# A change to a kernel

A Trainium2 kernel in raw Bass for eight cores. Each change is traced through the code before it is run; then its result is given, and at the end why.

## The inputs

From the reference program:

~~~python
kernel_name = 'mk_seq_postln_d1_jaxref_2048_4cf0e2'
def setup_inputs(seed: int = 0):
    np.random.seed(seed)
    _w = jnp.asarray
    def _L0_attn_setup():
        import jax, jax.numpy as jnp
        import numpy as np
        DIM = 2048
        H = 16
        KV = 4
        D = DIM // H
        G = H // KV
        ROPE_MAX = 2048
        def _rope_cache():
            inv_freq = 1.0 / 10000.0 ** (jnp.arange(0, D, 2, dtype=jnp.float32) / D)
            t = jnp.arange(ROPE_MAX, dtype=jnp.float32)
            freqs = jnp.einsum('i,j->ij', t, inv_freq)
            emb = jnp.concatenate([freqs, freqs], axis=-1)
            return (jnp.cos(emb)[None, None], jnp.sin(emb)[None, None])
        def _rotate_half(x):
            x1, x2 = jnp.split(x, 2, axis=-1)
            return jnp.concatenate([-x2, x1], axis=-1)
        key = jax.random.key(seed)
        ks = jax.random.split(key, 9)
        s = 0.02
        return {'x': jax.random.normal(ks[0], (2, 2048, DIM), dtype=jnp.float32), 'wq': jax.random.normal(ks[1], (DIM, DIM), dtype=jnp.float32) * s, 'bq': jax.random.normal(ks[2], (DIM,), dtype=jnp.float32) * s, 'wk': jax.random.normal(ks[3], (D * KV, DIM), dtype=jnp.float32) * s, 'bk': jax.random.normal(ks[4], (D * KV,), dtype=jnp.float32) * s, 'wv': jax.random.normal(ks[5], (D * KV, DIM), dtype=jnp.float32) * s, 'bv': jax.random.normal(ks[6], (D * KV,), dtype=jnp.float32) * s, 'wo': jax.random.normal(ks[7], (DIM, DIM), dtype=jnp.float32) * s, 'bo': jax.random.normal(ks[8], (DIM,), dtype=jnp.float32) * s}
    _L0_attn_in = _L0_attn_setup()
    def _L0_ffn_setup():
        import jax, jax.numpy as jnp
        import numpy as np
        QMAX = 127.0
        EPS = 1e-08
        def _quant_dequant(v, axis):
            scale = jnp.max(jnp.abs(v), axis=axis, keepdims=True) / QMAX
            scale = jnp.maximum(scale, EPS)
            q = jnp.clip(jnp.round(v / scale), -QMAX, QMAX)
            return q * scale
        def _ste(v, axis):
            return v + jax.lax.stop_gradient(_quant_dequant(v, axis) - v)
        key = jax.random.key(seed)
        k1, k2, k3 = jax.random.split(key, 3)
        H, I = (2048, 5632)
        x = jax.random.normal(k1, (4, 2048, H), dtype=jnp.float32)
        w_gate_up = jax.random.normal(k2, (2 * I, H), dtype=jnp.float32) * H ** (-0.5)
        w_down = jax.random.normal(k3, (H, I), dtype=jnp.float32) * I ** (-0.5)
        return {'x': x, 'w_gate_up': w_gate_up, 'w_down': w_down}
    _L0_ffn_in = _L0_ffn_setup()
    _d = {
        "L0_attn_x": _L0_attn_in["x"],
        "L0_attn_wq": _L0_attn_in["wq"],
        "L0_attn_bq": _L0_attn_in["bq"],
        "L0_attn_wk": _L0_attn_in["wk"],
        "L0_attn_bk": _L0_attn_in["bk"],
        "L0_attn_wv": _L0_attn_in["wv"],
        "L0_attn_bv": _L0_attn_in["bv"],
        "L0_attn_wo": _L0_attn_in["wo"],
        "L0_attn_bo": _L0_attn_in["bo"],
        "L0_ffn_w_gate_up": _L0_ffn_in["w_gate_up"],
        "L0_ffn_w_down": _L0_ffn_in["w_down"],
    }
    _x0 = _d["L0_attn_x"]
    _d["L0_attn_x"] = jax.random.normal(jax.random.fold_in(jax.random.key(seed), 1), (4, 4096, 2048), dtype=_x0.dtype)
    del _x0
    return _d
~~~

## The kernel

This version passes the check below. Parts that the changes do not touch are left out, as marked.

~~~python
import contextlib
import numpy as np
import ml_dtypes
import concourse.bass as bass
import concourse.mybir as mybir
from concourse.bass_utils import run_bass_kernel_spmd
F32 = mybir.dt.float32
BF16 = mybir.dt.bfloat16
F16 = mybir.dt.float16
I32 = mybir.dt.int32
AF = mybir.ActivationFunctionType
ALU = mybir.AluOpType
AX = mybir.AxisListType
BF = ml_dtypes.bfloat16
class Cfg:
    def __init__(self):
        self.S, self.C, self.I, self.H, self.KV, self.TG = (4096, 2048, 5632,
                                                            16, 4, 1024)
        self.T = self.S // 2
        self.D = 128
        self.NC = self.C // 128
        self.NS = self.S // 128
# ... lines 23 to 28 left out
def host_consts(cfg):
    D, H, G, TG = cfg.D, cfg.H, cfg.G, cfg.TG
    half = D // 2
    inv_freq = 1.0 / 10000.0 ** (np.arange(0, D, 2, dtype=np.float64) / D)
    rts = np.zeros((D, H, D), dtype=np.float64)
    for h in range(H):
# ... lines 35 to 37 left out
        R = np.diag(cos)
# ... lines 39 to 49 left out
def host_beta(cfg, core_half):
    NG, NS, T = cfg.NG, cfg.NS, cfg.T
    beta = np.zeros((128, NG * NS), dtype=np.float32)
    for g in range(NG):
        for j in range(NS):
            if j >= NS // 2:
                beta[:, g * NS + j] = float(core_half)
            elif j < g * cfg.NMIX:
                beta[:, g * NS + j] = 1.0
    return beta
class Sem:
    __slots__ = ("h", "n", "name", "log_seen")
    def __init__(self, es, nc, name):
        self.h = es.enter_context(nc.semaphore(name))
        self.n = 0
        self.name = name
        self.log_seen = 0
    def will(self, k=1):
        self.n += k
        assert self.n < 2 ** 31
        return self.n
class Prog:
    ENGS = ("sync", "tensor", "vector", "scalar", "gpsimd")
    def __init__(self):
        self.ops = {e: [] for e in self.ENGS}
    def op(self, eng, meth, *args, waits=(), inc=None, **kw):
        tot = None
        if inc is not None:
            tot = inc[0].will(inc[1])
        self.ops[eng].append((meth, args, kw, tuple(waits), inc))
        return tot
    def wait(self, eng, sem, val):
        if val > 0:
            self.ops[eng].append(("__wait__", (sem, val), {}, (), None))
    def sem_inc(self, eng, sem, k=1):
        tot = sem.will(k)
        self.ops[eng].append(("__inc__", (sem, k), {}, (), None))
        return tot
# ... lines 88 to 113 left out
    def _fx(fix, s, v):
        if fix is None:
            return v
        m = fix.get(s.name)
        return v if m is None else m["map"].get(v, v)
def _build(cfg, collect=None, fix=None):
    nc = bass.Bass("TRN2", target_bir_lowering=False)
    S, T, C, I, H, KV, HD, TG = (cfg.S, cfg.T, cfg.C, cfg.I, cfg.H, cfg.KV,
# ... lines 122 to 124 left out
    KVD = KV * HD
# ... lines 126 to 150 left out
    P = Prog()
    es = contextlib.ExitStack()
    with es:
        _s = lambda nm: Sem(es, nc, nm)
        pe, ve, ac, gp, bar = (_s("pe"), _s("ve"), _s("ac"), _s("gp"),
                               _s("bar"))
        def V(meth, *a, w=(), **k):
            return (ve, P.op("vector", meth, *a, waits=w, inc=(ve, 1), **k))
        def A(out, in_, func, w=(), **k):
            k.setdefault("bias", 0.0)
            k.setdefault("scale", 1.0)
            return (ac, P.op("scalar", "activation", out, in_, func, waits=w,
                             inc=(ac, 1), **k))
        def M(meth, *a, w=(), last=False, **k):
            n = P.op("tensor", meth, *a, waits=w,
                     inc=(pe, 1) if last else None, **k)
            return (pe, n) if last else None
        def GO(meth, *a, w=(), **k):
            return (gp, P.op("gpsimd", meth, *a, waits=w, inc=(gp, 1), **k))
        def D(sem, out, in_, w=()):
            return (sem, P.op("sync", "dma_start", out=out, in_=in_, waits=w,
                              inc=(sem, 16)))
        def GD(sem, out, in_, w=()):
            return (sem, P.op("gpsimd", "dma_start", out=out, in_=in_,
                              waits=w, inc=(sem, 16)))
        def barrier():
            for eng in Prog.ENGS:
                P.sem_inc(eng, bar, 1)
            t = bar.n
            for eng in Prog.ENGS:
                P.wait(eng, bar, t)
        def bcast3(ap, n):
            return bass.AP(ap.tensor, ap.offset,
                           [[ap.ap[0][0], 128], [0, n], [1, ap.ap[-1][1]]])
        BASE = 16512
        R2 = 65536
        CO = 131072
        R3 = CO + 4960
        def at(name, off, cols, dtp):
            return nc.alloc_sbuf_tensor_at(name, [128, cols], dtp,
                                           offset=BASE + off)
        co = [CO]
        def const(name, cols, dtp, size):
            t = at(name, co[0], cols, dtp)
            co[0] += (cols * size + 31) // 32 * 32
            assert co[0] <= R3
            return t
# ... lines 198 to 221 left out
        pS = [nc.alloc_psum_tensor(f"pS{i}", [128, 1024], F32)
              for i in range(2)]
        pV = nc.alloc_psum_tensor("pV", [128, 1024], F32)
        pM = nc.alloc_psum_tensor("pM", [128, 1024], F32)
        half = lambda t, i: t[:, i * 512:(i + 1) * 512]
# ... lines 227 to 265 left out
        hst = [at(f"hst{i}", R3 + 68608 + i * 2048, 512, F32)
               for i in range(4)]
# ... lines 268 to 293 left out
        def stage(src, cast_eng, dst, w=()):
            nonlocal sc_n
            i = sc_n % 3
            sc_n += 1
            ld = D(lst[i], stg[i][:], src,
                   w=[st_free[i]] if i in st_free else ())
            if cast_eng == "v":
                t = V("tensor_copy", dst, stg[i][:], w=[ld] + list(w))
            else:
                t = A(dst, stg[i][:], AF.Identity, w=[ld] + list(w))
            st_free[i] = t
            return t
        hblk = [4, 5, 6, 7, 0, 1, 2, 3]
        x_t, wk_t, wv_t, kv_done = {}, {}, {}, {}
        def load_x(o, cc):
            x_t[o, cc] = stage(
                xb_d[hblk[o], cc], "v",
                xo[:, (o % 4) * 8192 + cc * 2048:
                   (o % 4) * 8192 + (cc + 1) * 2048],
                w=[kv_done[o - 4]] if o >= 4 else ())
# ... lines 314 to 331 left out
        n_id = D(ldr, idf16[:], idh_d)
        wq_ld, wq_free = {}, {}
        def load_wq(n):
            if n < NG * H:
                wq_ld[n] = GD(lwq[n % 2], wqb[n % 2][:], wq_d[n % H],
                              w=[wq_free[n - 2]] if n >= 2 else
                              [kv_done[7] if n else kv_done[1]])
        banks = [half(pS[0], 0), half(pS[0], 1), half(pS[1], 0),
                 half(pS[1], 1), half(pV, 0), half(pV, 1)]
        bfree = [[] for _ in range(6)]
        bn = 0
        m_free = {0: [], 1: []}
# ... lines 344 to 346 left out
        def xs(o, c, a, b):
            s = (o % 4) * 8192 + c * 512
            return xo[:, s + a:s + b]
# ... lines 350 to 362 left out
        def v_mm(o, tt, b, cs):
            tok = None
            for c in cs:
                w = []
                if c % 4 == 0:
                    w = [x_t[o, c // 4], wv_t[c // 4]]
                if c == 0:
                    w += bfree[b]
                tok = M("matmul", banks[b], xs(o, c, tt * 128, tt * 128 + 128),
                        wvb[:, c * KVD:(c + 1) * KVD], start=(c == 0),
                        stop=(c == NC - 1), w=w, last=(c == NC - 1))
            return tok
        def k_ev(o, kv, b, tok):
            ks = k_fm[:, kv * S + hblk[o] * 512:kv * S + (hblk[o] + 1) * 512]
            t = A(ks, banks[b], AF.Identity, bias=bk[:, kv:kv + 1],
                  w=[tok, n_c])
            bfree[b] = [t]
            kq[o, kv] = t
        def k_sq(o, kv):
            i = kv % 2
            ks = k_fm[:, kv * S + hblk[o] * 512:kv * S + (hblk[o] + 1) * 512]
            kq[o, kv] = GO("tensor_tensor", sq[:, i * 512:(i + 1) * 512], ks,
                           ks, ALU.mult, w=[kq[o, kv]] + sq_free[i])
        def k_max(o, kv):
            nonlocal kmx_t
            i = kv % 2
            tok = M("matmul", half(pM, i), onesb[:],
                    sq[:, i * 512:(i + 1) * 512], start=True, stop=True,
                    w=[kq[o, kv], t_ob] + m_free[i], last=True)
            sq_free[i] = [tok]
            kmx_t = V("reduce_max", kmx[:, kv * 8 + o:kv * 8 + o + 1],
                      half(pM, i), axis=AX.X, w=[tok])
            m_free[i] = [kmx_t]
        def v_ev(o, tt, b, tok):
            t = V("tensor_tensor",
                  v_tm[:, (hblk[o] * 4 + tt) * KVD:
                       (hblk[o] * 4 + tt + 1) * KVD],
                  banks[b], bvb[:], ALU.add, w=[tok, n_c])
            bfree[b] = [t]
            return t
# ... lines 403 to 421 left out
        def q_pre(n, th):
            h = n % H
            qs[th] = V("tensor_scalar", qpre[:, th * 512:(th + 1) * 512],
                       half(pM, th), bq[:, h:h + 1], csc[:], ALU.add,
                       ALU.mult, w=[q_h[n, th], n_c, t_sc])
            m_free[th] = [qs[th]]
        def q_rot(n, th):
            h = n % H
            sl = slice(th * 512, (th + 1) * 512)
            tok = M("matmul", half(pM, th), rts[:, h * 128:(h + 1) * 128],
                    qpre[:, sl], start=True, stop=True,
                    w=[qs[th], n_id] + m_free[th], last=True)
            qh_t[n] = V("tensor_copy", qh[n % 2][:, sl], half(pM, th),
                        w=[tok])
            m_free[th] = [qh_t[n]]
            qs[th] = V("tensor_tensor", sq[:, sl], qh[n % 2][:, sl],
                       qh[n % 2][:, sl], ALU.mult, w=[qh_t[n]] + sq_free[th])
        def q_max(n, th):
            tok = M("matmul", half(pM, th), onesb[:],
                    sq[:, th * 512:(th + 1) * 512], start=True, stop=True,
                    w=[qs[th]] + m_free[th], last=True)
            sq_free[th] = [tok]
            qs[th] = V("reduce_max", q2c[:, th:th + 1], half(pM, th),
                       axis=AX.X, w=[tok] + q2_free)
            m_free[th] = [qs[th]]
# ... lines 447 to 546 left out
        NH = NG * H
        NK = NH * NS
# ... lines 549 to 555 left out
        pv_cp, at_st, norm_t = {}, {}, {}
        sat = [_s("sat0"), _s("sat1")]
        def slot(k):
            return pring[:, (k % 12) * TG:(k % 12 + 1) * TG]
# ... lines 560 to 626 left out
        def tree_push(k):
            carry[:] = [tree_l0(k), 0]
            tree_settle()
        def tree_settle():
            lv = carry[1]
            if lv == len(levels):
                levels.append(None)
            if levels[lv] is None:
                levels[lv] = carry[0]
                carry[0] = None
        def tree_merge():
            if carry[0] is None:
                return
            (i, t), lv = carry
            a, ta = levels[lv]
            t = V("tensor_tensor", tree_s[a][:], tree_s[a][:],
                  tree_s[i][:], ALU.add, w=[ta, t])
            pool.append((i, [t]))
            levels[lv] = None
            carry[:] = [(a, t), lv + 1]
            tree_settle()
        def tree_root(n):
            i, t = levels.pop()
            assert all(x is None for x in levels) and carry[0] is None
            levels.clear()
            t = V("tensor_tensor", tree_s[i][:, 0:TG], tree_s[i][:, 0:TG],
                  tree_s[i][:, TG:2 * TG], ALU.add, w=[t])
            root[n] = (i, t)
# ... lines 655 to 659 left out
        def sums(n):
            i, t = root[n]
            ps = pM[0:8, 512:640]
            tok = None
            for c in range(8):
                tok = M("matmul", ps, esel[:, c * 8:(c + 1) * 8],
                        tree_s[i][:, c * 128:(c + 1) * 128], start=(c == 0),
                        stop=(c == 7), w=[t, t_e] + m_free[1] if c == 0 else
                        (), last=(c == 7))
            pool.append((i, [tok]))
            r8 = rr[0:8, (n % 2) * 128:(n % 2 + 1) * 128]
            t = V("reciprocal", r8, ps,
                  w=[tok] + ([rr_st[n - 2]] if n >= 2 else []))
            m_free[1] = [t]
            rr_st[n] = D(srr[n % 2], rrow_d[n % 2], r8,
                         w=[t] + ([rb_ld[n - 2]] if n >= 2 else []))
            row = rrow_d[n % 2]
            rb_ld[n] = D(lrb, rcp[:], bass.AP(row.tensor, row.offset,
                                              [[0, 128], [1, TG]]),
                         w=[rr_st[n]] + ([norm_t[n - 1]] if n else []))
        def norm(n):
            norm_t[n] = V("tensor_tensor", ato[n % 2][:], pvraw[:], rcp[:],
                          ALU.mult, w=[rb_ld[n], pv_cp[n]] +
                          ([at_st[n - 2]] if n >= 2 else []))
            at_st[n] = D(sat[n % 2], at_d[n // H, n % H], ato[n % 2][:],
                         w=[norm_t[n]])
        def pv_copy(n):
            pv_cp[n] = V("tensor_copy", pvraw[:], pV[:],
                         w=[pv_tok[n * NS + NS - 1]] +
                         ([norm_t[n - 1]] if n else []))
        swo = _s("swo")
        wo_pre = []
        def wo_cast(i):
            wo_pre.append(GD(swo, wobf_d[i * 256:(i + 1) * 256, :],
                             wo_d[i * 256:(i + 1) * 256, :]))
# ... lines 695 to 697 left out
        def load_at(tt, w):
            g = tt // 8
            src = at_d[g].rearrange("h p t -> p h t")[
                :, :, (tt % 8) * 128:(tt % 8 + 1) * 128]
            at_ld[tt] = D(lat[tt % 2],
                          ati[tt % 2][:].rearrange("p (h t) -> p h t", t=128),
                          src, w=list(w) + [at_st[g * H + H - 2],
                                            at_st[g * H + H - 1]])
        def q_step(n, j):
            if j >= 23:
                if n + 2 < NH:
                    q_proj(n + 2, j - 23, j - 22)
            elif n + 1 < NH:
                if n == 0 and j < 7:
                    q_proj(1, NC * j // 7, NC * (j + 1) // 7)
                else:
                    q_proj(n + 1, j + 9, j + 10)
        last_l0 = []
        LAG = 3
        scores(0)
        scores(1)
        for k in range(NK):
            n, j = divmod(k, NS)
            exps(k)
            if j == LAG - 1 and n:
                values(k - LAG)
            if k + 2 < NK:
                scores(k + 2)
            if n:
# ... lines 727 to 732 left out
                if j == 22:
                    norm(n - 1)
            if n + 1 < NH:
                if j == 7:
                    q_pre(n + 1, 0)
# ... lines 738 to 749 left out
            q_step(n, j)
            if n == 0 and j == 0:
                load_wq(2)
            if j == 24:
                load_wq(n + 3)
            if 2 <= n < 10 and j == 28:
                wo_cast(n - 2)
            if n == NH - 2 and j == 22:
                wo_ld = D(lwo, wo[:].rearrange("p (c o) -> p c o", o=C),
                          wobf_d.rearrange("(c p) o -> p c o", p=128),
                          w=[q_mm[NH - 1], wo_pre[-1]])
                load_at(0, [q_mm[NH - 2]])
                load_at(1, [q_mm[NH - 1]])
            if k >= LAG and j != LAG - 1:
                values(k - LAG)
            if j % 4 == 3:
# ... lines 766 to 768 left out
        for i in range(LAG):
            values(NK - LAG + i)
        pv_copy(NH - 1)
        for i in range(3):
            tree_merge()
        tree_root(NH - 1)
        pv_end = pv_tok[NK - 1]
        tree_end = last_l0[0]
# ... lines 777 to 780 left out
        n_bo = D(lbo, bob[:], bass.AP(bo_d.tensor, bo_d.offset,
                                      [[0, 128], [1, C]]),
                 w=[pv_end, tree_end])
        xb_t, xt_free, x2_st, x2c_t, qx_t = {}, {}, {}, {}, {}
        q16_rd = {}
        def load_xt(tt):
            if tt < NT:
                ld = D(lxt[tt % 2], xt[tt % 2][:],
                       xown_d[tt * 128:(tt + 1) * 128, :],
                       w=xt_free[tt - 2] if tt >= 2 else [pv_end, tree_end])
                xb_t[tt] = GO("tensor_tensor", xt[tt % 2][:], xt[tt % 2][:],
                              bob[:], ALU.add, w=[ld, n_bo])
        trb = {"n": 0, "ev": [None, None]}
        def transposes(srcs, first):
            b = trb["n"] % 2
            trb["n"] += 1
            ps = half(pM, b).bitcast(F16)
            w = list(first) + ([trb["ev"][b]] if trb["ev"][b] else m_free[b])
            tok = None
            for j, s in enumerate(srcs):
                tok = M("transpose", ps[:, j * 128:(j + 1) * 128], s,
                        idf16[:], w=w if j == 0 else (),
                        last=(j == len(srcs) - 1))
            return b, ps, tok
        wld, quant_t, sc_t, rc_t = {}, {}, {}, {}
        wtr_t, wt_ev, mm_done = {}, {}, {}
        rbuf = lambda r: 0 if r == 1 else r % 4
        qbuf = lambda r: 0 if r == 1 else r % 2
        raw_user = {}
        q_user = {}
        def load_w(r, w=()):
            if r >= 2 * NI:
                return
            b = rbuf(r)
            wl = list(w) + ([quant_t[raw_user[b]]] if b in raw_user else [])
            wld[r] = D(lwr4[b], wraw[b][:], w1_d[r], w=wl)
            raw_user[b] = r
        wmx_t, wmt_t, wsp_t, wsr_t, wr_t, wml_t = {}, {}, {}, {}, {}, {}
        def absmax(r, w=()):
            if r >= 2 * NI:
                return
            wmx_t[r] = V("reduce_max", wmx(r)[:],
                         wraw[rbuf(r)][:].rearrange("p (i k) -> p i k",
                                                    i=128),
                         axis=AX.X, apply_absolute_value=True,
                         w=[wld[r]] + list(w) +
                         ([wmt_t[r - 2]] if r >= 2 else
                          [wmt_t[0]] if r else []))
        def w_scale(r):
            if r >= 2 * NI:
                return
            b = trb["n"] % 2
            trb["n"] += 1
            ps = half(pM, b)[:, 0:128]
            wmt_t[r] = M("transpose", ps, wmx(r)[:], idf32[:],
                         w=[wmx_t[r], n_id] +
                         ([trb["ev"][b]] if trb["ev"][b] else m_free[b]),
                         last=True)
            q = qsc[:, r % 4:r % 4 + 1]
            t = V("reduce_max", q, ps, axis=AX.X, w=[wmt_t[r]])
            trb["ev"][b] = t
            t = V("tensor_scalar", s1a[:, r:r + 1], q, 1.0 / 127.0, 1e-8,
                  ALU.mult, ALU.max, w=[t])
            sc_t[r] = t
            i = r % 4
            col = qsc[:, 4 + i:5 + i]
            rc_t[r] = V("reciprocal", col, s1a[:, r:r + 1],
                        w=[t] + ([wsp_t[r - 4]] if r >= 4 else []))
        def w_spread(r):
            if r >= 2 * NI:
                return
            i = r % 4
            wsp_t[r] = A(wsp(r)[:], onesf32[:], AF.Identity,
                         scale=qsc[:, 4 + i:5 + i],
                         w=[rc_t[r], t_o] +
                         ([wsr_t[r - 2]] if r >= 2 else
                          [wsr_t[0]] if r else []))
        def w_row(r):
            if r >= 2 * NI:
                return
            b = trb["n"] % 2
            trb["n"] += 1
            ps = half(pM, b)[:, 0:128]
            wsr_t[r] = M("transpose", ps, wsp(r)[:], idf32[:],
                         w=[wsp_t[r], n_id] +
                         ([trb["ev"][b]] if trb["ev"][b] else m_free[b]),
                         last=True)
            wr_t[r] = A(wrow(r)[:], ps, AF.Identity,
                        w=[wsr_t[r]] + ([wml_t[r - 2]] if r >= 2 else
                                        [wml_t[0]] if r else []))
            trb["ev"][b] = wr_t[r]
        def quant(r, w=()):
            if r >= 2 * NI:
                return
            b = qbuf(r)
            x = wraw[rbuf(r)][:].rearrange("p (i k) -> p i k", i=128)
            rw = wrow(r)[:]
            wml_t[r] = V("tensor_tensor", x, x,
                         bass.AP(rw.tensor, rw.offset,
                                 [[rw.ap[0][0], 128], [1, 128], [0, NC]]),
                         ALU.mult, w=[wr_t[r], wmx_t[r]])
            wl = list(w) + ([wtr_t[q_user[b]]] if b in q_user else [])
            quant_t[r] = A(wq16[b][:].rearrange("p (k i) -> p k i", i=128),
                           wraw[rbuf(r)][:].rearrange("p (i k) -> p k i",
                                                      i=128),
                           AF.Identity, bias=c1536[:], w=[wml_t[r], t_c] + wl)
            q_user[b] = r
            if r >= 2:
                load_w(r + 4)
        def w_out(r, w=()):
            if r >= 2 * NI:
                return
            p = r // 2
            t = V("tensor_scalar", wT[p % 2][r % 2][:], wq16[qbuf(r)][:],
                  1536.0, None, ALU.subtract,
                  w=[quant_t[r]] + list(w) +
                  ([mm_done[p - 2]] if p >= 2 else []))
            wtr_t[r] = t
            wt_ev[p, r % 2] = t
        xev = {}
        def x_transposes(tt):
            for hf in range(2):
                b, ps, tok = transposes(
                    [q16[tt % 2][:, (hf * 8 + j) * 128:(hf * 8 + j + 1) * 128]
                     for j in range(8)], [qx_t[tt], n_id])
                q16_rd[tt] = tok
                o = xqT[:, hf * 8 * T + tt * 128:]
                dst = bass.AP(o.tensor, o.offset,
                              [[o.ap[0][0], 128], [T, 8], [1, 128]])
                t = V("tensor_scalar", dst,
                      ps.rearrange("p (k c) -> p k c", k=8), 1536.0, None,
                      ALU.subtract, w=[tok])
                trb["ev"][b] = t
                xev[tt] = t
        t_row, sx_t, xc_t = {}, {}, {}
        tr_prev = []
        def x_cols(k, tmp, w):
            for j in range(4):
                c = k * 4 + j
                xc_t[k] = V("tensor_scalar", tmp[:, j * 128:(j + 1) * 128],
                            onesf32[:], sx_all[:, c:c + 1], None, ALU.mult,
                            w=[t_o, sx_t[k * 4 + 3]] + list(w) + tr_prev
                            if j == 0 else ())
        def x_row(k, tmp, ps, wp=()):
            nonlocal tr_prev
            tr = None
            for j in range(4):
                tr = M("transpose", ps[:, j * 128:(j + 1) * 128],
                       tmp[:, j * 128:(j + 1) * 128], idf32[:],
                       w=[xc_t[k], n_id, pv_cp[NH - 1]] + tr_prev + list(wp)
                       if j == 0 else (), last=(j == 3))
            t_row[k] = V("tensor_copy", rowb[:, k * 512:(k + 1) * 512],
                         ps[:, 0:512], w=[tr])
            tr_prev = [tr, t_row[k]]
        lw2 = _s("lw2")
        sp_w2 = _s("sp_w2")
        sp_h4 = [_s(f"sp_h{i}") for i in range(4)]
        w2ld, w2quant_t = {}, {}
        def load_w2(b):
            if b < NC:
                w2ld[b] = D(lw2, w2raw[:], w2_d[b * 128:(b + 1) * 128, :],
                            w=[w2quant_t[b - 1]] if b else [wo_mm])
        y_ev = {}
        rows_tmp = at("rows_tmp", R3 + 18432, 512, F32)
        load_xt(0)
        load_xt(1)
        for tt in range(NT):
            for ob in range(NOB):
                bank = banks[ob]
                tok = None
                w = [at_ld[tt], wo_ld]
                w += [y_ev[tt - 1, ob]] if tt else [e_tok[NK - 1],
                                                   e_tok[NK - 2]]
                for h in range(H):
                    tok = M("matmul", bank, ati[tt % 2][:, h * 128:(h + 1) * 128],
                            wo[:, h * C + ob * 512:h * C + (ob + 1) * 512],
                            start=(h == 0), stop=(h == H - 1),
                            w=w if h == 0 else (), last=(h == H - 1))
                y = xt[tt % 2]
                y_ev[tt, ob] = V("tensor_tensor",
                                 y[:, ob * 512:(ob + 1) * 512], bank,
                                 y[:, ob * 512:(ob + 1) * 512], ALU.add,
                                 w=[tok, xb_t[tt]])
                t = V("bn_stats", bst[:, ob * 6:(ob + 1) * 6],
                      y[:, ob * 512:(ob + 1) * 512], w=[y_ev[tt, ob]])
                if ob == 0 and tt in (10, 13):
                    w_scale(0 if tt == 10 else 1)
                    w_spread(0 if tt == 10 else 1)
                if ob == 0 and tt % 4 == 1 and tt > 1:
                    x_cols(tt // 4 - 1, rows_tmp, [norm_t[NH - 1]])
                if ob == 2:
                    if tt % 4 == 1 and tt > 1:
                        x_row(tt // 4 - 1, rows_tmp, half(pV, 0))
                    if tt == 10:
                        w_row(0)
                    if tt == 11:
                        w_out(0)
                    if tt == 13:
                        w_row(1)
                    if tt == 15:
                        w_out(1, tr_prev)
            wo_mm = tok
            if tt:
                x_transposes(tt - 1)
            if tt + 2 < NT:
                load_at(tt + 2, [wo_mm])
            if tt == NT - 1:
                load_w(2, [wo_mm])
                load_w(3, [wo_mm])
                load_w(4)
                load_w(5, [wo_mm])
# ... lines 992 to 1000 left out
            t = V("reduce_max", lnw[:, 0:1], y[:], axis=AX.X,
                  apply_absolute_value=True, w=[tn])
            sx_t[tt] = V("tensor_scalar", sx_all[:, tt:tt + 1], lnw[:, 0:1],
                         1.0 / 127.0, 1e-8, ALU.mult, ALU.max, w=[t])
# ... lines 1005 to 1009 left out
                         w=[t, tn, t_c] +
                         ([q16_rd[tt - 2]] if tt >= 2 else []))
            x2c_t[tt] = A(x2b[:], y[:], AF.Identity,
                          w=[tn] + ([x2_st[tt - 1]] if tt else []))
            xt_free[tt] = [x2c_t[tt], qx_t[tt]]
            x2_st[tt] = D(sx2, x2_d[tt * 128:(tt + 1) * 128, :], x2b[:],
                          w=[x2c_t[tt]])
            load_xt(tt + 2)
            if tt == 0:
                sums(NH - 1)
            if tt == 1:
                norm(NH - 1)
            if tt == 8:
                load_w(0, [norm_t[NH - 1]])
            if tt == 9:
                absmax(0)
            if tt == 10:
                quant(0)
                load_w(1)
            if tt == 12:
                absmax(1)
            if tt == 13:
                quant(1)
        xr = [xt_free[NT - 2][0], xt_free[NT - 1][0]]
        t_hz = GO("memset", hmax[:], 0.0, w=xr)
        w2rc, w2tr, w2store = {}, {}, {}
        def w2_absmax(b, part):
            q = qsc[:, 8 + part:9 + part]
            HI = I // 2
            t = V("reduce_max", q, w2raw[:, part * HI:(part + 1) * HI],
                  axis=AX.X, apply_absolute_value=True, w=[w2ld[b]])
            if part:
                t = V("tensor_tensor", qsc[:, 10:11], qsc[:, 8:9],
                      qsc[:, 9:10], ALU.max, w=[t])
                t = V("tensor_scalar", s2a[:, b:b + 1], qsc[:, 10:11],
                      1.0 / 127.0, 1e-8, ALU.mult, ALU.max, w=[t])
                w2rc[b] = V("reciprocal", qsc[:, 11:12], s2a[:, b:b + 1],
                            w=[t] + ([w2quant_t[b - 1]] if b else []))
        def w2_quant(b):
            w2quant_t[b] = A(w2q16[:], w2raw[:], AF.Identity, bias=c1536[:],
                             scale=qsc[:, 11:12],
                             w=[w2rc[b], w2ld[b]] +
                             ([w2tr[b - 1]] if b else []))
            load_w2(b + 1)
        def w2_batch(b, j):
            n = min(8, NI - j * 8)
            bk, ps, tok = transposes(
                [w2q16[:, (j * 8 + i) * 128:(j * 8 + i + 1) * 128]
                 for i in range(n)], [w2quant_t[b]])
# ... lines 1059 to 1062 left out
            t = V("tensor_scalar", w2Ts[:, j * 1024:j * 1024 + n * 128],
                  ps[:, 0:n * 128], 1536.0, None, ALU.subtract, w=w)
            trb["ev"][bk] = t
            if j == (NI - 1) // 8:
                w2store[b] = D(sp_w2, w2T_d[b], w2Ts[:], w=[t])
        NST = 4 * NI
# ... lines 1069 to 1078 left out
        ab_t = {}
        pGU = [pS[0], pS[1], pV]
        def finish_h(s):
            p, k = steps[s]
            stt_t[s] = V("scalar_tensor_tensor", hst[s % 4][:],
                         pGU[s % 3][:, 512:1024],
                         s1a[:, 2 * p + 1:2 * p + 2], sg[s % 2][:], ALU.mult,
                         ALU.mult,
                         w=[silu_t[s], sc_t[2 * p + 1]] +
                         ([hs_t[s - 4], hmo[s - 4]] if s >= 4 else
                          tr_prev + [q16_rd[NT - 1], x2_st[NT - 1]]))
            hs_t[s] = D(sp_h4[s % 4],
                        h_d[k * 4:k * 4 + 4, :, p * 128:(p + 1) * 128]
                        .rearrange("q p t -> p q t"),
                        hst[s % 4][:].rearrange("p (q t) -> p q t", t=128),
                        w=[stt_t[s]])
            ab_t[s] = A(hab[s % 2][:], hst[s % 4][:], AF.Abs,
                        w=[stt_t[s]] + ([hmo[s - 2]] if s >= 2 else []))
        def h_max(s):
            k = steps[s][1]
            hm_t[k] = V("tensor_tensor", hmax[:, k * 512:(k + 1) * 512],
                        hab[s % 2][:], hmax[:, k * 512:(k + 1) * 512],
                        ALU.max, w=[ab_t[s], hm_t.get(k, t_hz)])
            hmo[s] = hm_t[k]
        HI2 = NI // 2
        HW = HI2 * 128
        MAGIC = 12582912.0
# ... lines 1106 to 1123 left out
        s2row = at("s2row", R3 + 68608, C, F32)
        pY = [banks[b] for b in (4, 5, 0, 1, 2, 3)]
        pX = [half(pM, 0), half(pM, 1)]
        seq = [(tg, ob, hf) for tg in range(NT // 4) for ob in range(NOB)
               for hf in range(2)]
        sl_ld, sl_free = {}, {}
        def load_slab(n, w=()):
            if n >= len(seq):
                return
            _, ob, hf = seq[n]
            w = list(w) + ([sl_free[n - 3]] if n >= 3 else [])
            for b in range(4):
                sl_ld[n] = D(lsl[n % 3],
                             slab[n % 3][:, b * HW:(b + 1) * HW],
                             w2T_d[ob * 4 + b][:, hf * HW:(hf + 1) * HW],
                             w=w if b == 0 else ())
# ... lines 1140 to 1142 left out
        def load_h(n, w=()):
            if n >= 2 * NT:
                return
            tt, hf = hseq[n]
            hr_ld[n] = D(lhr[n % 2], hraw[n % 2][:],
                         h_d[tt][:, hf * HW:(hf + 1) * HW],
                         w=list(w) + ([hr_free[n - 2]] if n >= 2 else []))
# ... lines 1150 to 1154 left out
        def h_scale(g4):
            px = pX[0]
            tk = None
            for j in range(4):
                tt = g4 * 4 + j
                tk = M("transpose", px[:, j * 128:(j + 1) * 128],
                       hmax[:, tt * 128:(tt + 1) * 128], idf32[:],
                       w=[hm_t[g4]] + px_free[0] if j == 0 else (),
                       last=(j == 3))
            c0, c1 = g4 * 4, g4 * 4 + 4
            t = V("tensor_reduce", qsc[:, 0:4],
# ... lines 1166 to 1175 left out
        def row_cols(cols, w):
            t1 = None
            for j in range(4):
                t1 = A(rtmp[:, j * 128:(j + 1) * 128], onesf32[:],
                       AF.Identity, scale=cols[j],
                       w=[t_o] + list(w) + tmp_rd if j == 0 else ())
            return t1
        def row_out(t1, dst, w=()):
            tr = None
            for j in range(4):
                tr = M("transpose", pX[1][:, j * 128:(j + 1) * 128],
                       rtmp[:, j * 128:(j + 1) * 128], idf32[:],
                       w=[t1, n_id] + px_free[1] if j == 0 else (),
                       last=(j == 3))
            tmp_rd[:] = [tr]
            t = A(dst, pX[1], AF.Identity, w=[tr] + list(w))
            px_free[1] = [t]
            return t
        def h_cols(g4):
            return row_cols([rra[:, g4 * 4 + j:g4 * 4 + j + 1]
                             for j in range(4)], [t_sh[g4], quant_t[87]])
        def h_row(g4, t1):
            t_rr[g4] = row_out(t1, rowb[:, g4 * 512:(g4 + 1) * 512],
                               [gt_t[NST - 7 + 2 * g4]])
        def s2_cols(g4):
            return row_cols([s2a[:, g4 * 4 + j:g4 * 4 + j + 1]
                             for j in range(4)], ())
        def s2_row(g4, t1):
            t_s2[g4] = row_out(t1, s2row[:, g4 * 512:(g4 + 1) * 512], h_all)
# ... lines 1205 to 1232 left out
            if e >= 4:
                quant_h(e - 4, [w2tr[NC - 1], w2store[NC - 1]])
        steps = [divmod(i, 4) for i in range(NST)]
        L = NI - 1
        steps[-8:] = [(q, g) for g in range(4) for q in (L - 1, L)]
        for s in range(NST):
            p, k = steps[s]
            e = s - (NST - 8)
            if s == 0:
                absmax(2, [wo_mm])
                absmax(3)
            elif s == 1:
                w_scale(2)
                w_spread(2)
                w_scale(3)
                w_spread(3)
                absmax(4)
            elif s == 2:
                w_row(2)
                w_row(3)
                quant(2)
                quant(3, xr)
                w_scale(4)
                w_spread(4)
            elif s == 3:
                w_row(4)
                w_out(2, xr)
                w_out(3, xr)
                absmax(5)
            elif e < 0:
                if k == 0:
                    w_scale(2 * (p + 1) + 1)
                    w_spread(2 * (p + 1) + 1)
                    quant(2 * (p + 1))
                    if p == L - 2:
                        absmax(2 * L)
                if k == 1:
                    w_row(2 * (p + 1) + 1)
                    if p == L - 2:
                        w_scale(2 * L)
                        w_spread(2 * L)
                        absmax(2 * L + 1)
                    else:
                        absmax(2 * (p + 2))
                    w_out(2 * (p + 1))
                if k == 2:
                    if p == L - 2:
                        w_row(2 * L)
                        w_scale(2 * L + 1)
                        w_spread(2 * L + 1)
                    else:
                        w_scale(2 * (p + 2))
                        w_spread(2 * (p + 2))
                    quant(2 * (p + 1) + 1)
                    if p == L - 2:
                        quant(2 * L)
                if k == 3:
                    w_out(2 * (p + 1) + 1)
                    if p == L - 2:
                        w_row(2 * L + 1)
                        quant(2 * L + 1)
                    else:
                        w_row(2 * (p + 2))
                        absmax(2 * (p + 2) + 1)
            elif e == 0:
                w_out(2 * L)
                w_out(2 * L + 1)
            for f in w2plan.get(s, ()):
                f()
            if s >= 2 and e <= 1:
                h_max(s - 2)
            if s >= 2:
                finish_h(s - 1)
            if e >= 1:
                h_max(s - 1)
            wm = [wt_ev[p, 0], wt_ev[p, 1], t_row.get(k, t_hz)]
            if s >= 3:
                wm.append(stt_t[s - 3])
            else:
                wm += [y_ev[NT - 1, 3], t_row[2]]
            if p == 0:
                wm.append(xev[k * 4 + 3])
            tok = None
            for gu in range(2):
                for c in range(NC):
                    tok = M("matmul", pGU[s % 3][:, gu * 512:(gu + 1) * 512],
                            wT[p % 2][gu][:, c * 128:(c + 1) * 128],
                            xqT[:, c * T + k * 512:c * T + (k + 1) * 512],
                            start=(c == 0), stop=(c == NC - 1),
                            w=wm if gu == 0 and c == 0 else (),
                            last=(c == NC - 1))
            if k == 3:
                mm_done[p] = tok
            if s == 1:
                x_transposes(NT - 1)
                finish_h(0)
                x_cols(3, hst[3], [x2_st[NT - 1]])
            if s == 2:
                b = trb["n"] % 2
                trb["n"] += 1
                x_row(3, hst[3], half(pM, b), [trb["ev"][b]])
                trb["ev"][b] = t_row[3]
            gt_t[s] = V("tensor_tensor", gt[s % 2][:], pGU[s % 3][:, 0:512],
                        rowb[:, k * 512:(k + 1) * 512], ALU.mult,
                        w=[tok] + ([silu_t[s - 2]] if s >= 2 else []))
            silu_t[s] = A(sg[s % 2][:], gt[s % 2][:], AF.Silu,
                          scale=s1a[:, 2 * p:2 * p + 1],
                          w=[gt_t[s], sc_t[2 * p]] +
                          ([stt_t[s - 2]] if s >= 2 else []))
            if e == 7:
                ffn1_mm = tok
                load_slab(1, [ffn1_mm])
            if e >= 0:
                ffn2_early(e)
# ... lines 1347 to 1354 left out
        def load_x2(n):
            if n < len(xseq):
                tt, ob = xseq[n]
                x2_ld[n] = D(lx2[n % 6], x2c[n % 6][:],
                             x2_d[tt * 128:(tt + 1) * 128,
                                  ob * 512:(ob + 1) * 512],
                             w=[x2_free[n - 6]] if n >= 6 else [ffn1_mm])
# ... lines 1362 to 1368 left out
        qn = 8
        def evict(tt, ob, bank, tok):
            nonlocal xn
            y = yt[tt % 4][:, ob * 512:(ob + 1) * 512]
            w = [tok, t_s2[ob]]
            if ob == 0:
                w += [y_free[tt - 4]] if tt >= 4 else h_all + px_free[0]
            t = V("scalar_tensor_tensor", y, bank, sha[:, tt:tt + 1],
                  s2row[:, ob * 512:(ob + 1) * 512], ALU.mult, ALU.mult, w=w)
            ev = t
            t = V("tensor_tensor", y, y, x2c[xn % 6][:], ALU.add,
                  w=[t, x2_ld[xn]])
# ... lines 1381 to 1384 left out
            bn_t[tt] = V("bn_stats", bst[:, c:c + 6], y, w=[t])
            return ev
        def layer_norm(tt):
            y = yt[tt % 4]
# ... lines 1389 to 1411 left out
        for n, (tg, ob, hf) in enumerate(seq):
            for t4 in range(4):
                tt = tg * 4 + t4
                bank = pY[(ev_n + t4) % 6]
                w = [sl_ld[n]] if t4 == 0 else []
                if ob == 0:
# ... lines 1418 to 1424 left out
                for i in range(HI2):
                    o = slab[n % 3][:, i * 128:]
                    mv = bass.AP(o.tensor, o.offset,
                                 [[o.ap[0][0], 128], [HW, 4], [1, 128]])
                    tok = M("matmul", bank,
                            hq[tt % 5][hf][:, i * 128:(i + 1) * 128], mv,
                            start=(hf == 0 and i == 0),
                            stop=(hf == 1 and i == HI2 - 1),
                            w=w if i == 0 else (), last=(i == HI2 - 1))
                if t4 == 3:
                    sl_free[n] = tok
# ... lines 1436 to 1440 left out
                if hf == 1:
                    ev_t[ev_n + t4] = evict(tt, ob, bank, tok)
                if ob == NOB - 1 and tg + 1 < NT // 4:
                    quant_h(qn)
                    qn += 1
                if ob == NOB - 1 and hf == 1:
                    layer_norm(tt)
                if n == 0 and t4 == 3:
                    row_tok.append(s2_cols(0))
                if n == 1 and t4 < 3:
                    row_tok.append(s2_cols(t4 + 1))
                if n == 2 and t4 < 3:
                    h_scale(t4 + 1)
                if n == 3:
# ... lines 1455 to 1464 left out
        def _(e):
            P.replay("sync", e, nc, collect, fix)
        @blk.tensor
        def _(e):
            P.replay("tensor", e, nc, collect, fix)
        @blk.vector
        def _(e):
            P.replay("vector", e, nc, collect, fix)
        @blk.scalar
        def _(e):
            P.replay("scalar", e, nc, collect, fix)
        @blk.gpsimd
        def _(e):
            P.replay("gpsimd", e, nc, collect, fix)
    return nc
def build(cfg):
    m = {}
    _build(cfg, collect=m)
    return _build(cfg, fix=m)
# ... lines 1484 to 1488 left out
    def chunks(w):
        o = w.shape[0]
        return cc(w.T.reshape(4, 4, 128, o).transpose(0, 2, 1, 3)
                  .reshape(4, 128, 4 * o))
# ... lines 1493 to 1513 left out
def kernel(L0_attn_x, L0_attn_wq, L0_attn_bq, L0_attn_wk, L0_attn_bk,
# ... lines 1515 to 1523 left out
    B = x.shape[0]
    outs = np.empty((B, cfg.S, cfg.C), dtype=np.float32)
    for c in range(8):
        b, half = divmod(c, 2)
# ... lines 1528 to 1530 left out
~~~

## The check

Each version is built for the chip and then run in the instruction-level simulator with its race detector on. The run must end, and the outputs must be finite and agree with the reference within bounds. A version can fail by a data race, a semaphore race, a deadlock, NaN or inf, wrong values, a read of memory that it has not written, or a refusal by the build. The simulator fills memory that was never written with NaN and refuses most reads of bytes that still belong to an earlier tile. The race detector takes semaphore waits and drains, with what follows from them, as order. Queue order serves between TensorE's matmuls and transposes, except in the row-tile case below; on another engine it does not order a compute instruction's write after an earlier compute instruction's read, whatever the distance. It also counts as data races, when nothing orders them, two engines on one PSUM bank and 32-partition quadrant, reads included; two matmuls from different row tiles of one tiling mode into one bank and quadrant; and two Pool instructions in which different Q7 cores both read or both write the same 16 partitions, the cores being counted from each operand's start partition. A wait on an engine's compute instruction covers its earlier compute instructions. Most reads of SBUF or PSUM bytes last written under another tensor's name are refused, padding included.

## Change 1, to the kernel above

~~~diff
--- before.py
+++ after.py
@@ -790,9 +790,9 @@
                        w=xt_free[tt - 2] if tt >= 2 else [pv_end, tree_end])
                 xb_t[tt] = GO("tensor_tensor", xt[tt % 2][:], xt[tt % 2][:],
                               bob[:], ALU.add, w=[ld, n_bo])
-        trb = {"n": 0, "ev": [None, None]}
+        trb = {"n": 0, "ev": [None, None], "banks": 2}
         def transposes(srcs, first):
-            b = trb["n"] % 2
+            b = trb["n"] % trb["banks"]
             trb["n"] += 1
             ps = half(pM, b).bitcast(F16)
             w = list(first) + ([trb["ev"][b]] if trb["ev"][b] else m_free[b])
@@ -816,6 +816,11 @@
             wld[r] = D(lwr4[b], wraw[b][:], w1_d[r], w=wl)
             raw_user[b] = r
         wmx_t, wmt_t, wsp_t, wsr_t, wr_t, wml_t = {}, {}, {}, {}, {}, {}
+        wslot = {"n": 0, "free": [[pv_cp[NH - 1]]] * 4, "bank": half(pV, 1)}
+        def w_slot():
+            i = wslot["n"] % 4
+            wslot["n"] += 1
+            return i, wslot["bank"][:, i * 128:(i + 1) * 128], wslot["free"][i]
         def absmax(r, w=()):
             if r >= 2 * NI:
                 return
@@ -829,16 +834,12 @@
         def w_scale(r):
             if r >= 2 * NI:
                 return
-            b = trb["n"] % 2
-            trb["n"] += 1
-            ps = half(pM, b)[:, 0:128]
+            i, ps, w = w_slot()
             wmt_t[r] = M("transpose", ps, wmx(r)[:], idf32[:],
-                         w=[wmx_t[r], n_id] +
-                         ([trb["ev"][b]] if trb["ev"][b] else m_free[b]),
-                         last=True)
+                         w=[wmx_t[r], n_id] + w, last=True)
             q = qsc[:, r % 4:r % 4 + 1]
             t = V("reduce_max", q, ps, axis=AX.X, w=[wmt_t[r]])
-            trb["ev"][b] = t
+            wslot["free"][i] = [t]
             t = V("tensor_scalar", s1a[:, r:r + 1], q, 1.0 / 127.0, 1e-8,
                   ALU.mult, ALU.max, w=[t])
             sc_t[r] = t
@@ -858,17 +859,13 @@
         def w_row(r):
             if r >= 2 * NI:
                 return
-            b = trb["n"] % 2
-            trb["n"] += 1
-            ps = half(pM, b)[:, 0:128]
+            i, ps, w = w_slot()
             wsr_t[r] = M("transpose", ps, wsp(r)[:], idf32[:],
-                         w=[wsp_t[r], n_id] +
-                         ([trb["ev"][b]] if trb["ev"][b] else m_free[b]),
-                         last=True)
+                         w=[wsp_t[r], n_id] + w, last=True)
             wr_t[r] = A(wrow(r)[:], ps, AF.Identity,
                         w=[wsr_t[r]] + ([wml_t[r - 2]] if r >= 2 else
                                         [wml_t[0]] if r else []))
-            trb["ev"][b] = wr_t[r]
+            wslot["free"][i] = [wr_t[r]]
         def quant(r, w=()):
             if r >= 2 * NI:
                 return
@@ -963,20 +960,20 @@
                                  w=[tok, xb_t[tt]])
                 t = V("bn_stats", bst[:, ob * 6:(ob + 1) * 6],
                       y[:, ob * 512:(ob + 1) * 512], w=[y_ev[tt, ob]])
-                if ob == 0 and tt in (10, 13):
-                    w_scale(0 if tt == 10 else 1)
-                    w_spread(0 if tt == 10 else 1)
+                if ob == 0 and tt % 4 == 2 and tt > 2:
+                    x_row(tt // 4 - 1, rows_tmp, half(pV, 0))
+                if ob == 0 and tt == 14:
+                    w_row(1)
                 if ob == 0 and tt % 4 == 1 and tt > 1:
                     x_cols(tt // 4 - 1, rows_tmp, [norm_t[NH - 1]])
                 if ob == 2:
-                    if tt % 4 == 1 and tt > 1:
-                        x_row(tt // 4 - 1, rows_tmp, half(pV, 0))
+                    if tt in (8, 12):
+                        w_scale(0 if tt == 8 else 1)
+                        w_spread(0 if tt == 8 else 1)
+                    if tt == 9:
+                        w_row(0)
                     if tt == 10:
-                        w_row(0)
-                    if tt == 11:
                         w_out(0)
-                    if tt == 13:
-                        w_row(1)
                     if tt == 15:
                         w_out(1, tr_prev)
             wo_mm = tok
@@ -1019,19 +1016,21 @@
                 sums(NH - 1)
             if tt == 1:
                 norm(NH - 1)
-            if tt == 8:
+            if tt == 6:
                 load_w(0, [norm_t[NH - 1]])
+            if tt == 7:
+                absmax(0)
             if tt == 9:
-                absmax(0)
-            if tt == 10:
                 quant(0)
                 load_w(1)
-            if tt == 12:
+            if tt == 11:
                 absmax(1)
-            if tt == 13:
+            if tt == 14:
                 quant(1)
         xr = [xt_free[NT - 2][0], xt_free[NT - 1][0]]
         t_hz = GO("memset", hmax[:], 0.0, w=xr)
+        trb["banks"] = 1
+        wslot.update(free=[[trb["ev"][1]]] * 4, bank=half(pM, 1))
         w2rc, w2tr, w2store = {}, {}, {}
         def w2_absmax(b, part):
             q = qsc[:, 8 + part:9 + part]
@@ -1242,18 +1241,10 @@
                 absmax(2, [wo_mm])
                 absmax(3)
             elif s == 1:
-                w_scale(2)
-                w_spread(2)
-                w_scale(3)
-                w_spread(3)
-                absmax(4)
+                pass
             elif s == 2:
                 w_row(2)
-                w_row(3)
                 quant(2)
-                quant(3, xr)
-                w_scale(4)
-                w_spread(4)
             elif s == 3:
                 w_row(4)
                 w_out(2, xr)
@@ -1305,7 +1296,7 @@
                 finish_h(s - 1)
             if e >= 1:
                 h_max(s - 1)
-            wm = [wt_ev[p, 0], wt_ev[p, 1], t_row.get(k, t_hz)]
+            wm = [wt_ev[p, 0], t_row.get(k, t_hz)]
             if s >= 3:
                 wm.append(stt_t[s - 3])
             else:
@@ -1314,12 +1305,23 @@
                 wm.append(xev[k * 4 + 3])
             tok = None
             for gu in range(2):
+                if gu and s == 1:
+                    for r in (2, 3):
+                        w_scale(r)
+                        w_spread(r)
+                    absmax(4)
+                if gu and s == 2:
+                    w_row(3)
+                    quant(3, xr)
+                    w_scale(4)
+                    w_spread(4)
                 for c in range(NC):
                     tok = M("matmul", pGU[s % 3][:, gu * 512:(gu + 1) * 512],
                             wT[p % 2][gu][:, c * 128:(c + 1) * 128],
                             xqT[:, c * T + k * 512:c * T + (k + 1) * 512],
                             start=(c == 0), stop=(c == NC - 1),
-                            w=wm if gu == 0 and c == 0 else (),
+                            w=() if c else wm if gu == 0 else
+                            [wt_ev[p, 1]],
                             last=(c == NC - 1))
             if k == 3:
                 mm_done[p] = tok
@@ -1328,10 +1330,8 @@
                 finish_h(0)
                 x_cols(3, hst[3], [x2_st[NT - 1]])
             if s == 2:
-                b = trb["n"] % 2
-                trb["n"] += 1
-                x_row(3, hst[3], half(pM, b), [trb["ev"][b]])
-                trb["ev"][b] = t_row[3]
+                x_row(3, hst[3], half(pM, 0), [trb["ev"][0]])
+                trb["ev"][0] = t_row[3]
             gt_t[s] = V("tensor_tensor", gt[s % 2][:], pGU[s % 3][:, 0:512],
                         rowb[:, k * 512:(k + 1) * 512], ALU.mult,
                         w=[tok] + ([silu_t[s - 2]] if s >= 2 else []))
~~~

### Trace

1. The diff, in order.
   - `trb` gains `"banks": 2`, and `transposes` takes its pM half modulo that count.
   - New `wslot`/`w_slot()`: four 128-column slots in one bank, first `half(pV, 1)`, with one free list per slot.
   - `w_scale` and `w_row` leave alternating pM halves for `w_slot()`. The slot's free list becomes the reader's token.
   - In the wo loop `x_row` moves from tt%4==1, ob 2 to tt%4==2, ob 0. `w_scale`/`w_spread` go to tt 8 and 12, `w_row` to tt 9 and 14, `w_out(0)` to tt 10.
   - `load_w(0)` moves to tt 6, `absmax(0)` to 7, `quant(0)`/`load_w(1)` to 9, `absmax(1)` to 11, `quant(1)` to 14.
   - After the loop, `trb["banks"] = 1` and the slot bank becomes `half(pM, 1)`.
   - In FFN step 1, `w_scale`/`w_spread` for 2 and 3 plus `absmax(4)` go between the gate and up halves. In step 2, `w_row(3)`, `quant(3)`, `w_scale(4)` and `w_spread(4)` go there too.
   - `wt_ev[p, 1]` moves from the gate's first matmul to the up half's first.
   - `x_row(3)` is fixed on `half(pM, 0)`.

2. Slots in the wo loop. NOB is 4, so the projection uses banks 0 to 3, which are pS[0] and pS[1]. `x_row` uses `half(pV, 0)`, so `half(pV, 1)` is apart from both. Its last earlier reader is `pv_copy(NH - 1)`, and each initial free list is `[pv_cp[NH - 1]]`. Closed for the first use.

3. Do neighbouring slots of `half(pV, 1)` collide? A free list covers only its own slot, while the PSUM rule is per bank and quadrant.
   - `w_scale(0)` takes slot 0: PE writes, DVE reads.
   - `w_row(0)` takes slot 1. Its PE transpose waits `wsp_t[0]`, which waited `rc_t[0]`, which is a DVE result after the `reduce_max` of slot 0. Ordered.
   - `w_scale(1)` takes slot 2 and waits `wmx_t[1]`. `absmax(1)` stands at tt 11 on DVE, after the `wml_t[0]` multiply of `quant(0)`, which waited `wr_t[0]`, the ACT read of slot 1. A wait on DVE covers its earlier instructions. Ordered.
   - `w_row(1)` takes slot 3 through `wsp_t[1]`, as for block 0. Ordered.

4. Moved wo-loop work.
   - `x_row(0..2)` run at tt 6, 10 and 14, each after `x_cols` at tt 5, 9 and 13. `x_cols` waits `tr_prev`, so `rows_tmp` is not overwritten early.
   - `t_row[2]` exists by tt 14, before FFN step 2 asks for it, and `w_out(1, tr_prev)` at tt 15 sees the last row's token.
   - `load_w(0)` at tt 6 waits `norm_t[NH - 1]`, set at tt 1. `absmax(0)` at 7 waits `wld[0]`. `w_scale(0)` at 8, `w_row(0)` at 9 and `quant(0)` at 9 follow in that order; for block 1 the order is 11, 12, 14, 14.
   - The region declarations of `wraw` are left out, so no overlap with another buffer is concluded.

5. The split of `wm`. The gate half reads `wT[p % 2][0]` and waits `wt_ev[p, 0]`. The up half reads `wT[p % 2][1]`, and its c==0 matmul waits `[wt_ev[p, 1]]`. For p=0 that is `w_out(1)` from tt 15; for p=1 it is `w_out(3)` at step 3, before step 4. The PSUM reuse waits stay on the gate half, ahead of the up half on PE. Step 2 writes pV: `wt_ev[0, 1]`, already waited on in step 0, follows `quant_t[1]`, then `wml_t[1]`, then `wr_t[1]`, so the last pV slot read is done. Closed.

6. Bank handover after the loop. `trb["banks"] = 1` keeps `transposes` on pM half 0, guarded by `trb["ev"][0]`. `x_row(3)` waits that entry and updates it. The slots take pM half 1 with `[[trb["ev"][1]]] * 4`, the eviction of the last transposes there. The update rebinds `free` to a fresh list and later assignments replace entries, so the shared inner list does no harm. `wslot["n"]` is 4 here, so the next slots are 0, 1, 2, 3.

7. Step 1, between the halves, `for r in (2, 3)`.
   - r=2, slot 0, columns 0:128 of `half(pM, 1)`: the PE transpose waits `wmx_t[2]`, `n_id` and the old `ev[1]`. The DVE `reduce_max` of that slot waits `wmt_t[2]`.
   - r=3, slot 1, columns 128:256 of the same 2 KiB bank: the PE transpose waits `wmx_t[3]`, `n_id` and the old `ev[1]`.
   - Does anything hold the r=3 transpose behind the r=2 `reduce_max`? `wmx_t[3]` is `absmax(3)`, issued on DVE in step 0 before that `reduce_max`; its tick is lower and cannot cover it. `w_spread(2)` is on ACT, and the r=3 transpose does not wait on it. `ev[1]` predates both. On PE nothing sits between the two transposes.
   - So once `wmt_t[2]` fires, DVE reads the bank while PE may write it, on all four quadrants. The Trainium skill's PSUM page says a different address in the same bank and quadrant still collides, and that any two different engines count. The old code gave r=2 and r=3 opposite pM halves, which kept them apart.

8. Can this pair be ordered the other way, with the r=3 write complete before the read? The `reduce_max` waits `wmt_t[2]`, the PE tick of the r=2 transpose, one below `wmt_t[3]`. It does not cover the r=3 transpose. No order exists in either direction, which is a data race.

9. Step 2.
   - `w_row(2)` takes slot 2 and waits `wsp_t[2]`. The DVE read of slot 1 could be open, but `x_transposes(NT - 1)` in step 1 now uses one half twice; its second PE batch waits the first batch's DVE eviction, issued after the r=3 `reduce_max`. Closed.
   - `w_row(3)` takes slot 3 and waits `wsp_t[3]`, an ACT tick from step 1 and before `wr_t[2]`, the ACT read of slot 2. The 16 gate matmuls between are not a semaphore order, and their `wm` names nothing after `wr_t[2]`. A second same-bank pair stands open.
   - `w_scale(4)` reuses slot 0. It waits `wmx_t[4]` and slot 0's DVE reader, not `wr_t[3]`, the ACT read of slot 3. A third pair.

10. Hang or build refusal? In step 1 PE waits `wmx_t[2]` and `wmx_t[3]`, queued on DVE ahead of `gt_t[0]`. `absmax(4)` waits `wmt_t[2]`, from PE before the up half. `gt_t[1]` comes later. No cycle appears. Slots are 128 fp32 columns inside a bank, legal for a PE transpose and for DVE or ACT reads. The bodies of `replay` and `w2_batch` are left out and give these instructions no printed extra wait.

11. Weighing. The wo-loop slots close through dependency chains. The FFN slots do not: the pair in step 7 has no wait in either direction and is met first, followed by the two in step 9. Values might still come out right in a simulation, since columns are disjoint, but the race detector counts the bank. The forecast is a data race through a PSUM bank conflict on `half(pM, 1)`.

Verdict before the run: it fails with a data race (chance of passing: 4 in 100).

### Result

The version failed with a data race.

~~~text
PsumBankConflict: PSUM bank conflict (core 0): PE WRITE(pM) and the earlier DVE READ(pM) both use PSUM bank 7, partitions 0-31, and nothing orders them: the earlier instruction is DVE instruction #1637 and engine PE is only synchronized with DVE instructions through #1635.
Prior Instruction I-27580 : DVE TensorReduce out=[dt.float32@qsc_62_set+2:[[16, 128], [1, 1]]] in=[dt.float32@pM_set+512:[[1024, 128], [1, 128]]] op=AluOpType.max axis=AxisListType.X  update:S[ve]++1
Current Instruction I-12837 :  PE Matmult out=[dt.float32@pM_set+640:[[1024, 128], [1, 128]]] in=[dt.float32@idf32_45_set:[[128, 128], [1, 128]], dt.float32@wmx1_126_set:[[128, 128], [1, 128]]] start_tensor_calc=True stop_tensor_calc=True is_transpose=True tile_size=(128, 128) tile_position=(0, 0)  update:S[pe]++1
~~~

## Trying a fix

Step 7 found it: DVE #1637 is `w_scale(2)`'s `reduce_max` on slot 0 (`pM_set+512`), the PE write `w_scale(3)`'s transpose into slot 1 (`pM_set+640`), both in bank 7; PE is synchronized only through #1635. Step 9's later pairs need the same bank-wide wait.

~~~diff
--- before.py
+++ after.py
@@ -817,9 +817,11 @@
             raw_user[b] = r
         wmx_t, wmt_t, wsp_t, wsr_t, wr_t, wml_t = {}, {}, {}, {}, {}, {}
-        wslot = {"n": 0, "free": [[pv_cp[NH - 1]]] * 4, "bank": half(pV, 1)}
+        wslot = {"n": 0, "ev": [pv_cp[NH - 1]], "at": 0,
+                 "bank": half(pV, 1)}
         def w_slot():
             i = wslot["n"] % 4
             wslot["n"] += 1
-            return i, wslot["bank"][:, i * 128:(i + 1) * 128], wslot["free"][i]
+            return (i, wslot["bank"][:, i * 128:(i + 1) * 128],
+                    [wslot["ev"][wslot["at"]]])
         def absmax(r, w=()):
             if r >= 2 * NI:
@@ -840,5 +842,5 @@
             q = qsc[:, r % 4:r % 4 + 1]
             t = V("reduce_max", q, ps, axis=AX.X, w=[wmt_t[r]])
-            wslot["free"][i] = [t]
+            wslot["ev"][wslot["at"]] = t
             t = V("tensor_scalar", s1a[:, r:r + 1], q, 1.0 / 127.0, 1e-8,
                   ALU.mult, ALU.max, w=[t])
@@ -866,5 +868,5 @@
                         w=[wsr_t[r]] + ([wml_t[r - 2]] if r >= 2 else
                                         [wml_t[0]] if r else []))
-            wslot["free"][i] = [wr_t[r]]
+            wslot["ev"][wslot["at"]] = wr_t[r]
         def quant(r, w=()):
             if r >= 2 * NI:
@@ -1031,5 +1033,5 @@
         t_hz = GO("memset", hmax[:], 0.0, w=xr)
         trb["banks"] = 1
-        wslot.update(free=[[trb["ev"][1]]] * 4, bank=half(pM, 1))
+        wslot.update(ev=trb["ev"], at=1, bank=half(pM, 1))
         w2rc, w2tr, w2store = {}, {}, {}
         def w2_absmax(b, part):
~~~

Each slot transpose now waits for the bank's last reader, and each reader waits for its own transpose, so all slot accesses form one chain. Every added wait names an instruction emitted earlier, so no cycle arises. Sharing `trb["ev"]` also keeps entry 1 current for any left-out code that likely takes it for `pX[1]`. The remaining risk is an overlap in left-out buffer declarations that the moved block work exposes, hidden so far by this fault. Chance of passing: 85 in 100.

The patched version passed the check.

The run confirms that ordering each slot transpose after the bank's last reader clears the report and that no second fault shows; the patched version was not run on a chip. The patch cures the fault and gives up any overlap between neighbouring slots, so the four slots no longer buy concurrency. That left-out code takes `trb["ev"]` for `pX[1]` is a guess; no run tested that sharing alone.

## Why change 1 failed

The Trainium skill's PSUM page gives the deciding rule: two different engines on one bank and 32-partition quadrant at once collide, even at different addresses. In the passing kernel `trb["n"] % 2` put the transposes for blocks 2 and 3 in opposite pM halves, each guarded by its bank's `ev`. By that page, accesses that overlap in time on a chip would raise a collision error and could give the reader wrong data.

The trace in hindsight. One side remark is false: step 10 says the body of `w2_batch` is left out, but most of it is printed and only lines 1059 to 1062 are missing. Step 7 decided the case, and step 8 closed the reverse order.

Step 9's further pairs, `w_row(3)` against `wr_t[2]` and `w_scale(4)` against `wr_t[3]`, were not run to a message. The first also rests on unseen `w2plan` entries between `w_row(2)` and the gate matmuls. The patched version has neither pair open, since both transposes wait for the bank's last reader. Step 10's absence of a hang leaned partly on left-out lines of `replay`; the patched version ran to its end.

To carry over. When a change packs several transposes into column slots of one PSUM bank, check that each PE write is ordered, directly or through a chain of waits and in either direction, against every access by another engine to the same bank and 32-partition quadrant, not just to its own slot. After the first, which waits for `pv_cp[NH - 1]`, the slots in the wo loop met this through chains, without a direct wait on the bank's last reader.
